# A change to a kernel

A Trainium2 kernel in raw Bass. Each change is traced through the code before it is run; then its result is given, and at the end why.

## The inputs

The reference program's inputs, by name, type and shape:

~~~text
x: float32 [16, 128, 128]
ctx_1024: float32 [16, 128, 128]
L0_attn_Wq: float32 [128, 128]
L0_attn_Wk: float32 [128, 128]
L0_attn_Wv: float32 [128, 128]
L0_xattn_Wq: float32 [128, 128]
L0_xattn_bq: float32 [128]
L0_xattn_Wk: float32 [128, 128]
L0_xattn_bk: float32 [128]
L0_xattn_Wv: float32 [128, 128]
L0_xattn_bv: float32 [128]
L0_xattn_Wo: float32 [128, 128]
L0_xattn_bo: float32 [128]
L0_ffn_router_w: float32 [8, 128]
L0_ffn_expert_weights: float32 [8, 128, 128]
~~~

## The kernel

This version passes the check below. Parts that the changes do not touch are left out, as marked.

~~~python
from contextlib import ExitStack
import numpy as np
import concourse.bass as bass
from concourse import mybir
from concourse.alu_op_type import AluOpType as ALU
ACT = mybir.ActivationFunctionType
AX = mybir.AxisListType
F32 = mybir.dt.float32
BF16 = mybir.dt.bfloat16
B, N, C = 16, 128, 128
H, D = 16, 8
E = 8
GB = 4
NG = B // GB
TW = GB * N
HALF = H // 2
TERMS = 6
ROWS = TERMS * 2 * D
DEPTH = ROWS + 4
SELF, CONTEXT, CROSS, FFN = "self", "context", "cross", "ffn"
Q, K, CONTEXT_K = range(3)
EPS = 1e-5
class Step:
    def __init__(self, i, c, per=4):
        self.i, self.c, self.per = i, c, per
    def __add__(self, k):
        return Step(self.i, self.c + k, self.per)
    def count(self, per=1, more=0):
        static = per * self.c + more
        return static if self.i is None else self.i * (per * self.per) + static
    def turn(self, per=1, more=0):
        static = per * (self.c // 4) + more
        return static if self.i is None else self.i * per + static
    def slot(self, n):
        return self.c % n
    def ring(self):
        group = self.c // 4
        return group % 2 if self.i is None else (self.i + group) % 2
def build(nc, x, ctx_in, wq1, wk1, wv1, wq2, bq2, wk2, bk2, wv2, bv2, wo2, bo2, router, experts,
          constants, out):
    with ExitStack() as stack:
        def sb(name, shape, dt=F32):
            return stack.enter_context(nc.sbuf_tensor(name, shape, dt))
        def sem(name):
            return stack.enter_context(nc.semaphore(name))
        ps01 = stack.enter_context(nc.psum_tensor("ps01", [128, 2, 512], F32))
        ps23 = stack.enter_context(nc.psum_tensor("ps23", [128, 2, 512], F32))
        ps4 = stack.enter_context(nc.psum_tensor("ps4", [128, 512], F32))
        ps5 = stack.enter_context(nc.psum_tensor("ps5", [128, 512], F32))
        ps6 = stack.enter_context(nc.psum_tensor("ps6", [128, 512], F32))
        ps7 = stack.enter_context(nc.psum_tensor("ps7", [128, 512], F32))
        constants_s = sb("constants_s", [128, 5, 128])
        ident_s, order_s, rotate_s, cos_s, sin_s = (constants_s[:, n, :] for n in range(5))
        ident_b = sb("ident_b", [128, 128], BF16)
        raw = sb("raw", [128, 7, 128])
        wt = sb("wt", [128, 9, 128])
        Q1, RQ1, K1, RK1, V1, Q2, K2, V2, O2 = range(9)
        bqk_raw, bqk = sb("bqk_raw", [128, 2]), sb("bqk", [128, 2])
        brow = sb("brow", [1, 2, 128])
        bvo = sb("bvo", [128, 2, 128])
        ones_row = sb("ones_row", [1, 128])
        router_raw, router_t = sb("router_raw", [E, 128]), sb("router_t", [128, E])
        experts_s = sb("experts_s", [128, E, 128])
        minus_ones = sb("minus_ones", [2, HALF * TW], BF16)
        falling = sb("falling", [128, E])
        minus_half = sb("minus_half", [128, B])
        zeros = sb("zeros", [128, HALF * D])
        hid = sb("hid", [128, B, C])
        context = sb("context", [128, B, C])
        stats = sb("stats", [128, B, 6])
        mean, rstd = sb("mean", [128, B]), sb("rstd", [128, B])
        ln_a, ln_b, ln_c, ln_d, ln_e, ln_f = (sb(f"ln_{n}", [128, B]) for n in "abcdef")
        xh = sb("xh", [128, GB, C])
        xg = sb("xg", [128, GB, C])
        xts = [sb(f"xt{q}", [128, TW]) for q in range(2)]
        xt = xts[0]
        rope_a = [sb(f"rope_a{o}", [128, TW]) for o in range(2)]
        rope_b = [sb(f"rope_b{o}", [128, TW]) for o in range(2)]
        full = [sb(f"full{o}", [128, TW]) for o in range(2)]
        rest = [sb(f"rest{o}", [128, TW]) for o in range(2)]
        part = [sb(f"part{o}", [128, 3, B * N], BF16) for o in (Q, K, CONTEXT_K)]
        vall = sb("vall", [128, B, C])
        qst = sb("qst", [128, 2, HALF, TW], BF16)
        kst = sb("kst", [128, 2, 2, HALF, TW], BF16)
        smax = [sb(f"smax{q}", [128, 2, HALF]) for q in range(2)]
        shift = [sb(f"shift{q}", [128, 2, 2, HALF], BF16) for q in range(2)]
        shift_t = [sb(f"shift_t{q}", [4 * HALF, N], BF16) for q in range(2)]
        probs = [sb(f"probs{q}", [128, 2, 2, 4, N]) for q in range(2)]
        vpad = [sb(f"vpad{q}", [128, HALF, 2, 32]) for q in range(2)]
        ot = [sb(f"ot{q}", [128, 2, N]) for q in range(2)]
        rsum = [sb(f"rsum{q}", [128, H]) for q in range(2)]
        att = [sb(f"att{q}", [128, H, D]) for q in range(2)]
        att_t = [sb(f"att_t{q}", [128, N]) for q in range(2)]
        xt_all = vall
        gate = sb("gate", [128, B, E])
        gbias = sb("gbias", [128, B])
        g_l, g_p, g_w, g_q, g_r = (sb(f"g_{n}", [128, B, E]) for n in "lpwqr")
        g_first = [sb(f"g_first{k}", [128, B, E]) for k in range(2)]
        g_s = sb("g_s", [128, 7, B])
        xe = [sb(f"xe{q}", [128, N]) for q in range(2)]
        term = [[sb(f"term{q}{h}", [128, C]) for h in range(2)] for q in range(2)]
        terms, sums = [sb(f"terms{q}", [128, C]) for q in range(2)], [sb(f"sums{q}", [128, C]) for q in range(2)]
        acc = [[sb(f"acc{q}{h}", [128, C]) for h in range(2)] for q in range(2)]
        scratch = [nc.dram_tensor(f"scratch{o}", [TERMS, 128, B * N], BF16).ap() for o in (Q, K, CONTEXT_K)]
        const_in, self_weights_in, weights_in, x_first, x_in, ctx_in_done, experts_in = (
            sem(n) for n in ("const_in", "self_weights_in", "weights_in", "x_first", "x_in", "ctx_in_done", "experts_in"))
        pool_const, dve_const, kst_zero, w_ps, w_sb, fill_out = (
            sem(n) for n in ("pool_const", "dve_const", "kst_zero", "w_ps", "w_sb", "fill_out"))
        x_stats = sem("x_stats")
        ln_step = {k: sem(f"ln_step_{k}") for k in (SELF, CROSS, FFN)}
        rstd_done = {k: sem(f"rstd_done_{k}") for k in (SELF, CROSS, FFN)}
        PROJECT = ("xh_done",
                   "x_ps",
                   "x_sb",
                   "proj",
                   "q_read", "k_read",
                   "q_full", "k_full",
                   "part1", "rest", "part2", "part3",
                   "v_sb")
        BIASED = ("xh_done", "x_ps", "x_sb", "proj",
                  "full",
                  "part1", "rest", "part2", "part3",
                  "v_sb")
        ATTEND = ("s_ps", "max_done",
                  "shift_hi", "shift_done", "shift_ps", "shift_sb",
                  "r_ps", "exp_done",
                  "vpad_done", "pv",
                  "ot_sb", "ot_ps",
                  "rsum_done", "att_done",
                  "att_ps", "att_sb", "y_ps", "bias_done",
                  "hid_done", "stat_done")
        S = {(ph, n): sem(f"{ph}_{n}") for ph, names in ((SELF, PROJECT + ATTEND), (CONTEXT, BIASED[1:]), (CROSS, BIASED[:-1] + ATTEND))
             for n in names}
        parts_out = {(ph, g): sem(f"{ph}_parts_out{g}")
                     for ph in (SELF, CONTEXT, CROSS) for g in range(NG)}
        stack_in = {(ph, j): sem(f"{ph}_stack_in{j}") for ph in (SELF, CROSS) for j in range(2)}
        shift_in = {(ph, q): sem(f"{ph}_shift_in{q}") for ph in (SELF, CROSS) for q in range(4)}
        (f_xh, f_xps, f_xsb, f_logits, f_exp, f_link, f_gate,
         f_xe, f_y, f_acc, f_term, f_terms, f_sums, f_result, f_out) = (
            sem(f"ffn_{n}") for n in ("xh", "x_ps", "x_sb", "logits", "exp", "link", "gate",
                                      "xe", "y", "acc", "term", "terms", "sums", "result", "out"))
        def need(eng, s, value):
            if not (isinstance(value, int) and value <= 0):
                eng.wait_ge(s, value)
        def groups(eng, body):
            body(Step(None, 0, 1), True)
            with eng.Fori(1, NG - 1) as i:
                body(Step(i, 0, 1), True)
            body(Step(None, NG - 1, 1), False)
        def steps(eng, body):
            for c in range(-2, GB):
                body(Step(None, c))
            with eng.Fori(1, NG - 1) as i:
                for c in range(GB):
                    body(Step(i, c))
            for c in range(B - GB, B + 4):
                body(Step(None, c))
        def tiles(eng, expert):
            for c in range(GB):
                expert(Step(None, c))
            with eng.Fori(1, NG - 1) as i:
                for c in range(GB):
                    expert(Step(i, c))
            for c in range(B - GB, B):
                expert(Step(None, c))
        def drain(ph, t, prepare):
            if ph == SELF and t.i is None and B <= t.c < B + NG - 1:
                prepare(CROSS, Step(None, t.c - B, 1))
        def live(b):
            return b.i is not None or 0 <= b.c < B
        def of_group(t, g):
            return t[:, bass.ds(g.count(GB), GB)]
        def batches(ap):
            return ap.rearrange("p (b n) -> p b n", b=GB)
        def part_of(o, n, g):
            return part[o][:, n, bass.ds(g.count(TW), TW)]
        block = stack.enter_context(nc.Block())
        @block.sync
        def _(sp):
            sp.dma_start(constants_s[:, :, :], constants.rearrange("k r c -> r k c")).then_inc(const_in, 16)
            for n, w in enumerate((wq1, wk1, wv1, wq2, wk2, wv2, wo2)):
                sp.dma_start(raw[:, n, :], w).then_inc(self_weights_in if n < 3 else weights_in, 16)
            for n, v in enumerate((bq2, bk2)):
                sp.dma_start(bqk_raw[:, n:n + 1], v.rearrange("(c a) -> c a", a=1)).then_inc(weights_in, 16)
            for n, v in enumerate((bv2, bo2)):
                sp.dma_start(brow[:, n, :], v.rearrange("(a c) -> a c", a=1)).then_inc(weights_in, 16)
            sp.dma_start(router_raw[:, :], router).then_inc(weights_in, 16)
            sp.dma_start(context[:, :, :], ctx_in.rearrange("b n c -> n b c")).then_inc(ctx_in_done, 16)
            sp.dma_start(experts_s[:, :, :], experts.rearrange("e h o -> h e o")).then_inc(experts_in, 16)
            sp.wait_ge(pool_const, 1)
            sp.wait_ge(kst_zero, 3)
            for a in range(2):
                sp.dma_start(kst[ROWS + 2 * a:ROWS + 2 * a + 2, :, a, :, :].rearrange("r q p n -> r q (p n)"),
                             minus_ones[:, :].unsqueeze(1).broadcast_to([2, 2, HALF * TW])).then_inc(fill_out, 16)
            def store_parts(ph, o, g, runs=range(3)):
                tokens = slice(g * TW, (g + 1) * TW)
                done = 2 * g + 1 + o if ph == SELF else g + 1
                sp.wait_ge(S[ph, "part2"], done)
                sp.wait_ge(S[ph, "part3"], done)
                for n in runs:
                    first, terms = ((0, 3), (3, 2), (5, 1))[n]
                    src = part[Q][:, 0:terms, tokens] if o == Q else part[o][:, n:n + 1, tokens].broadcast_to(
                        [128, terms, TW])
                    sp.dma_start(scratch[o][first:first + terms, :, tokens].rearrange("t c n -> c t n"), src).then_inc(
                        parts_out[ph, g], 16)
            def places(b):
                return slice(b * N, (b + 2) * N), b // GB % 2, slice(b % GB * N, (b % GB + 2) * N)
            def load_q(ph, b):
                tokens, ring, own = places(b)
                sp.dma_start(qst[0:ROWS, ring, :, own],
                             scratch[Q].rearrange("t (r p) n -> (t r) p n", p=HALF)[:, :, tokens]).then_inc(
                    stack_in[ph, b % GB // 2], 16)
            def load_k(ph, b):
                tokens, ring, own = places(b)
                src = scratch[K if ph == SELF else CONTEXT_K].rearrange("t (d a p) n -> a (t d) p n", a=2, p=HALF)
                for a in range(2):
                    sp.dma_start(kst[a:ROWS:2, ring, a, :, own], src[a, :, :, tokens]).then_inc(stack_in[ph, b % GB // 2], 16)
            def attend(ph):
                for b in range(-1, B + 1):
                    if 0 <= b < B:
                        sp.wait_ge(S[ph, "shift_sb"], b + 1)
                        sp.dma_start(qst[ROWS:DEPTH, b // GB % 2, :, N * (b % GB):N * (b % GB) + N], shift_t[b % 2][:, :]).then_inc(
                            shift_in[ph, b % 4], 16)
                    if ph == CROSS and 0 <= b < 3 * 2:
                        store_parts(CROSS, Q, 2 + b // 3, (b % 3,))
                    if ph == SELF and 0 <= b - 2 < 3 * NG:
                        store_parts(CONTEXT, CONTEXT_K, (b - 2) // 3, ((b - 2) % 3,))
                    ahead = b + 4
                    if ahead >= GB and ahead % 2 == 0 and ahead < B:
                        if ahead % GB == 0:
                            sp.wait_ge(parts_out[ph, ahead // GB], 16 * (6 if ph == SELF else 3))
                        need(sp, S[ph, "r_ps"], 4 * (b - 2))
                        load_q(ph, ahead)
                        load_k(ph, ahead)
            for g in range(NG):
                store_parts(SELF, Q, g)
                store_parts(SELF, K, g)
                if g == 1:
                    sp.wait_ge(parts_out[SELF, 0], 16 * 6)
                    sp.wait_ge(fill_out, 16 * 2)
                    for b in (0, 2):
                        load_q(SELF, b)
                        load_k(SELF, b)
            attend(SELF)
            for g in range(NG):
                sp.wait_ge(parts_out[CONTEXT, g], 16 * 3)
            sp.wait_ge(S[SELF, "r_ps"], 4 * B)
            load_k(CROSS, 0)
            load_k(CROSS, 2)
            store_parts(CROSS, Q, 0)
            sp.wait_ge(parts_out[CROSS, 0], 16 * 3)
            load_q(CROSS, 0)
            load_q(CROSS, 2)
            store_parts(CROSS, Q, 1)
            attend(CROSS)
            for g in range(NG):
                own = slice(GB * g, GB * (g + 1))
                sp.wait_ge(f_result, GB * (g + 1))
                sp.dma_start(out[own].rearrange("b n c -> n b c"), hid[:, own, :]).then_inc(f_out, 16)
            sp.wait_ge(f_out, 16 * NG)
        @block.tensor
        def _(pe):
            pe.wait_ge(const_in, 16)
            pe.wait_ge(self_weights_in, 16 * 3)
            for n, (src, order) in enumerate(((0, order_s), (0, rotate_s), (1, order_s), (1, rotate_s), (2, ident_s))):
                last = pe.matmul(ps01[:, n // 4, 128 * (n % 4):128 * (n % 4) + 128], raw[:, src, :], order, start=True, stop=True)
            last.then_inc(w_ps, 1)
            pe.wait_ge(w_sb, 1)
            def prepare_weights():
                pe.wait_ge(weights_in, 16 * 9)
                pe.wait_ge(dve_const, 2)
                for n, order in enumerate((order_s, order_s, ident_s, ident_s)):
                    pe.matmul(ps6[:, 128 * n:128 * n + 128], raw[:, 3 + n, :], order, start=True, stop=True)
                pe.matmul(ps7[:, 0:2], order_s, bqk_raw[:, :], start=True, stop=True)
                pe.matmul(ps7[:, 8:8 + E], router_raw[:, :], ident_s[0:E, 0:E], start=True, stop=True)
                pe.matmul(ps7[:, 128:384], ones_row[:, :], brow[:, :, :].rearrange("a b c -> a (b c)"),
                          start=True, stop=True).then_inc(w_ps, 1)
            def turn(ph, g):
                if ph == CONTEXT:
                    pe.wait_ge(ctx_in_done, 16)
                else:
                    pe.wait_ge(S[ph, "xh_done"], g.count(1, 1))
                need(pe, S[ph, "x_sb"], g.count(1))
                for j in range(GB):
                    last = pe.transpose(ps5[:, N * j:N * j + N],
                                        context[:, g.count(GB, j), :] if ph == CONTEXT else
                                        (xh, xg)[g.c % 2 if ph == CROSS else 0][:, j, :], ident_s)
                last.then_inc(S[ph, "x_ps"], 1)
            def values(ps, xt, w_v, signal):
                for j in range(GB):
                    last = pe.matmul(ps[:, C * j:C * j + C], xt[:, N * j:N * j + N], wt[:, w_v, :], start=True, stop=True)
                last.then_inc(signal, 1)
            def project_self(g, more):
                if not more:
                    prepare_weights()
                pe.wait_ge(S[SELF, "x_sb"], g.count(1, 1))
                for ps, read, w, w_rotated in ((ps01, "q_read", Q1, RQ1), (ps23, "k_read", K1, RK1)):
                    need(pe, S[SELF, read], g.count(1))
                    pe.matmul(ps[:, 0], wt[:, w, :], xt[:, :], start=True, stop=True)
                    pe.matmul(ps[:, 1], wt[:, w_rotated, :], xt[:, :], start=True, stop=True).then_inc(S[SELF, "proj"], 1)
                need(pe, S[SELF, "v_sb"], g.count(1))
                values(ps4, xt, V1, S[SELF, "proj"])
                turn(*((SELF, g + 1) if more else (CONTEXT, Step(None, 0, 1))))
            def project(ph, g):
                pe.wait_ge(S[ph, "x_sb"], g + 1)
                if ph == CONTEXT and g == 0:
                    pe.wait_ge(w_sb, 2)
                    pe.wait_ge(S[SELF, "k_read"], NG)
                    pe.wait_ge(S[SELF, "v_sb"], NG)
                need(pe, S[ph, "full"], g - 1)
                ps, weight = (ps01, Q2) if ph == CROSS else (ps23, K2)
                pe.matmul(ps[:, g % 2], wt[:, weight, :], xts[g % 2][:, :], start=True, stop=True).then_inc(S[ph, "proj"], 1)
                if ph == CONTEXT:
                    need(pe, S[CONTEXT, "v_sb"], g - 1)
                    values((ps4, ps6)[g % 2], xts[g % 2], V2, S[CONTEXT, "proj"])
            def attend(ph):
                for read in (((SELF, "q_read"), (CONTEXT, "full"), (CONTEXT, "v_sb")) if ph == SELF else
                             ((CROSS, "full"),)):
                    pe.wait_ge(S[read], NG)
                def scores(b, u, a):
                    q, own = b.ring(), slice(N * b.slot(4), N * b.slot(4) + N)
                    if u == 0 and a == 0:
                        if b.slot(2) == 0:
                            pe.wait_ge(stack_in[ph, b.slot(4) // 2], b.turn(48, 48))
                    need(pe, S[ph, "max_done"], b.count(4, 2 * u + a - 1))
                    for p in range(4 * u, 4 * u + 4):
                        last = pe.matmul(ps01[:, a, N * (p % 4):N * (p % 4) + N], qst[0:ROWS, q, p, own], kst[0:ROWS, q, a, p, own],
                                         start=True, stop=True)
                    last.then_inc(S[ph, "s_ps"], 1)
                def shifted(b, u, a):
                    q, own = b.ring(), slice(N * b.slot(4), N * b.slot(4) + N)
                    if u == 0 and a == 0:
                        pe.wait_ge(shift_in[ph, b.slot(4)], b.turn(16, 16))
                    need(pe, S[ph, "exp_done"], b.count(4, 2 * u + a - 1))
                    for p in range(4 * u, 4 * u + 4):
                        last = pe.matmul(ps23[:, a, N * (p % 4):N * (p % 4) + N], kst[0:DEPTH, q, a, p, own], qst[0:DEPTH, q, p, own],
                                         start=True, stop=True)
                    last.then_inc(S[ph, "r_ps"], 1)
                def weigh(b, r):
                    if r == 0:
                        pe.wait_ge(S[ph, "exp_done"], b.count(4, 4))
                        pe.wait_ge(S[ph, "vpad_done"], b.count(1, 1))
                        need(pe, S[ph, "ot_sb"], b.count(1))
                    for s in range(2):
                        for j in range(4):
                            p = 2 * j + s
                            last = pe.matmul(ps4[32 * j:32 * j + 32, N * r:N * r + N], vpad[b.slot(2)][:, 4 * r + j, s, :],
                                             probs[b.slot(2)][:, p // 4, r, p % 4, :], start=(s == 0), stop=(s == 1),
                                             tile_position=(0, 32 * j))
                    if r == 1:
                        last.then_inc(S[ph, "pv"], 1)
                def step(t):
                    if live(t + 2):
                        scores(t + 2, 0, 0)
                        scores(t + 2, 0, 1)
                    if live(t):
                        shifted(t, 0, 0)
                        shifted(t, 0, 1)
                    b = t + 1
                    if live(b):
                        pe.wait_ge(S[ph, "shift_done"], b.count(1, 1))
                        need(pe, S[ph, "shift_sb"], b.count(1))
                        pe.transpose(ps5[0:4 * HALF, 0:N // 2].bitcast(BF16),
                                     shift[b.slot(2)][:, :, :, :].rearrange("n a s p -> n (a s p)"),
                                     ident_b[:, :]).then_inc(S[ph, "shift_ps"], 1)
                    b = t + -2
                    if live(b):
                        pe.wait_ge(S[ph, "ot_sb"], b.count(1, 1))
                        need(pe, S[ph, "att_done"], b.count(1))
                        for r in range(2):
                            last = pe.transpose(ps6[:, N * r:N * r + N], ot[b.slot(2)][:, r, :], ident_s)
                        last.then_inc(S[ph, "ot_ps"], 1)
                    b = t + -3
                    if ph == CROSS and live(b):
                        pe.wait_ge(S[ph, "att_done"], b.count(1, 1))
                        need(pe, S[ph, "hid_done"], b.count(1))
                        pe.transpose(ps7[:, 0:N], att[b.slot(2)][:, :, :].rearrange("n h d -> n (h d)"),
                                     ident_s).then_inc(S[ph, "att_ps"], 1)
                    if live(t + -1):
                        weigh(t + -1, 0)
                    if live(t + 2):
                        scores(t + 2, 1, 0)
                        scores(t + 2, 1, 1)
                    if live(t):
                        shifted(t, 1, 0)
                        shifted(t, 1, 1)
                    b = t + -3
                    if ph == CROSS and live(b):
                        pe.wait_ge(S[ph, "att_sb"], b.count(1, 1))
                        pe.matmul(ps7[:, N:N + C], att_t[b.slot(2)][:, :], wt[:, O2, :], start=True,
                                  stop=True).then_inc(S[ph, "y_ps"], 1)
                    if live(t + -1):
                        weigh(t + -1, 1)
                for c in range(-2, B + 4):
                    step(Step(None, c))
                    if ph == SELF and B < c < B + NG - 1:
                        project(CROSS, c - B - 1)
                    drain(ph, Step(None, c), turn)
                    if ph == CROSS and c > B:
                        front(c - B - 1)
            def front(g):
                if g < NG:
                    pe.wait_ge(f_xh, g + 1)
                    if g == 0:
                        pe.wait_ge(S[CROSS, "max_done"], 4 * B)
                    if g >= 2:
                        pe.wait_ge(f_xsb, g - 1)
                    for j in range(GB):
                        last = pe.transpose((ps5[:, :], ps01[:, 0])[g % 2][:, N * j:N * j + N], (xh, xg)[g % 2][:, j, :],
                                            ident_s)
                    last.then_inc(f_xps, 1)
                if g >= 1:
                    pe.wait_ge(f_xsb, g)
                    for b in range(GB * (g - 1), GB * g):
                        last = pe.matmul(ps01[:, 1, E * b:E * b + E], xt_all[:, b, :], router_t[:, :], start=True, stop=True)
                    if g == NG:
                        last.then_inc(f_logits, 1)
            turn(SELF, Step(None, 0, 1))
            groups(pe, project_self)
            for g in range(NG):
                if g < NG - 1:
                    turn(CONTEXT, Step(None, g + 1, 1))
                project(CONTEXT, g)
            attend(SELF)
            project(CROSS, NG - 2)
            turn(CROSS, Step(None, NG - 1, 1))
            project(CROSS, NG - 1)
            attend(CROSS)
            for g in range(NG - 1, NG + 1):
                front(g)
            def expert(b):
                y = (ps23, ps01)[b.slot(2)]
                pe.wait_ge(f_xe, b.count(1, 1))
                if b.i is None and b.c == 1:
                    pe.wait_ge(f_link, 2)
                need(pe, f_acc, b.count(6, -6))
                need(pe, f_term, b.count(2, -2))
                for h, first in enumerate((0, 3, 6)):
                    bank = (y[:, 0], y[:, 1], (ps4, ps6)[b.slot(2)][:, :])[h]
                    count = (3, 3, 2)[h]
                    last = pe.matmul(bank[:, 0:count * C], xe[b.slot(2)][:, :],
                                     experts_s[:, first:first + count, :].rearrange("h e o -> h (e o)"), start=True, stop=True)
                last.then_inc(f_y, 1)
            pe.wait_ge(experts_in, 16)
            tiles(pe, expert)
        @block.scalar
        def _(act):
            act.dma_start(hid[:, 0:GB, :], x[0:GB].rearrange("b n c -> n b c")).then_inc(x_first, 16)
            act.dma_start(hid[:, GB:B, :], x[GB:B].rearrange("b n c -> n b c")).then_inc(x_in, 16)
            act.wait_ge(w_ps, 1)
            nc.scalar.copy(wt[:, 0:4, :].rearrange("i n o -> i (n o)"), ps01[:, 0])
            nc.scalar.copy(wt[:, 4, :], ps01[:, 1, 0:128]).then_inc(w_sb, 1)
            def copy_weights():
                act.wait_ge(w_ps, 2)
                nc.scalar.copy(wt[:, 5:9, :].rearrange("i n o -> i (n o)"), ps6[:, :])
                nc.scalar.copy(bqk[:, :], ps7[:, 0:2])
                nc.scalar.copy(router_t[:, :], ps7[:, 8:8 + E])
                nc.scalar.copy(bvo[:, :, :].rearrange("n a c -> n (a c)"), ps7[:, 128:384]).then_inc(w_sb, 1)
                act.wait_ge(w_sb, 2)
            def copy_inputs(ph, g):
                act.wait_ge(S[ph, "x_ps"], g.count(1, 1))
                need(act, S[ph, "proj"], g.count(3) if ph == SELF else
                     {CONTEXT: 2, CROSS: 1}[ph] * (g.c - 1))
                nc.scalar.copy(xts[0 if ph == SELF else g.c % 2][:, :], ps5[:, :]).then_inc(S[ph, "x_sb"], 1)
            def project_self(g, more):
                for o, whole in ((Q, "q_full"), (K, "k_full")):
                    act.wait_ge(S[SELF, whole], g.count(1, 1))
                    nc.scalar.copy(part_of(o, 0, g), full[o][:, :]).then_inc(S[SELF, "part1"], 1)
                    if o == Q:
                        act.wait_ge(S[SELF, "proj"], g.count(3, 3))
                        nc.scalar.copy(of_group(vall, g), batches(ps4[:, :])).then_inc(S[SELF, "v_sb"], 1)
                        if more:
                            copy_inputs(SELF, g + 1)
                        else:
                            copy_weights()
                            copy_inputs(CONTEXT, Step(None, 0, 1))
                for o in (Q, K):
                    act.wait_ge(S[SELF, "rest"], g.count(2, o + 1))
                    nc.scalar.copy(part_of(o, 1, g), rest[o][:, :]).then_inc(S[SELF, "part2"], 1)
            def project(ph, g):
                o = Q if ph == CROSS else CONTEXT_K
                if ph == CONTEXT and g < NG - 1:
                    copy_inputs(ph, Step(None, g + 1, 1))
                if g < NG:
                    act.wait_ge(S[ph, "full"], g + 1)
                    nc.scalar.copy(part_of(o, 0, Step(None, g, 1)), full[g % 2][:, :]).then_inc(S[ph, "part1"], 1)
                last = g if ph == CROSS else g - 1
                if last >= 0:
                    act.wait_ge(S[ph, "rest"], last + 1)
                    nc.scalar.copy(part_of(o, 1, Step(None, last, 1)), rest[last % 2][:, :]).then_inc(S[ph, "part2"], 1)
            def attend(ph):
                def exponentials(b, u):
                    for a in range(2):
                        act.wait_ge(S[ph, "r_ps"], b.count(4, 2 * u + a + 1))
                        if u == 0:
                            need(act, S[ph, "pv"], b.count(1, -1))
                        nc.scalar.activation(probs[b.slot(2)][:, u, a, :, :].rearrange("m p n -> m (p n)"), ps23[:, a, :],
                                             ACT.Exp, scale=D ** -0.5).then_inc(S[ph, "exp_done"], 1)
                def step(t):
                    b = t + 1
                    if live(b):
                        act.wait_ge(S[ph, "shift_ps"], b.count(1, 1))
                        old = b + -2
                        if live(old):
                            act.wait_ge(shift_in[ph, old.slot(4)], old.turn(16, 16))
                        nc.scalar.copy(shift_t[b.slot(2)][:, :], ps5[0:4 * HALF, 0:N // 2].bitcast(BF16)).then_inc(
                            S[ph, "shift_sb"], 1)
                    if live(t):
                        exponentials(t, 0)
                    b = t + -3
                    if ph == CROSS and live(b):
                        act.wait_ge(S[ph, "att_ps"], b.count(1, 1))
                        need(act, S[ph, "y_ps"], b.count(1, -1))
                        nc.scalar.copy(att_t[b.slot(2)][:, :], ps7[:, 0:N]).then_inc(S[ph, "att_sb"], 1)
                    if live(t):
                        exponentials(t, 1)
                    b = t + -1
                    if live(b):
                        act.wait_ge(S[ph, "pv"], b.count(1, 1))
                        need(act, S[ph, "ot_ps"], b.count(1, -1))
                        nc.scalar.copy(ot[b.slot(2)][:, :, :].rearrange("c r n -> c (r n)"), ps4[:, 0:2 * N]).then_inc(
                            S[ph, "ot_sb"], 1)
                    drain(ph, t, copy_inputs)
                    if ph == CROSS and t.i is None and t.c > B:
                        front(t.c - B - 1)
                steps(act, step)
            def front(g):
                act.wait_ge(f_xps, g + 1)
                nc.scalar.copy(xt_all[:, GB * g:GB * (g + 1), :].rearrange("c b n -> c (b n)"),
                               (ps5[:, :], ps01[:, 0])[g % 2]).then_inc(f_xsb, 1)
# ... lines 531 to 543 left out
            def copy_tile(b):
                need(act, f_y, b.count(1, -1))
                nc.scalar.copy(xe[b.slot(2)][:, :], xt_all[:, b.count(), :]).then_inc(f_xe, 1)
            def expert(b):
                if not (b.i is None and b.c >= B - 1):
                    copy_tile(b + 1)
                act.wait_ge(f_y, b.count(1, 1))
                if b.i is None and b.c == 0:
                    act.wait_ge(f_gate, 1)
                need(act, f_result, b.count(1, -1))
                for h in range(2):
                    nc.scalar.activation(term[b.slot(2)][h][:, :], (ps4, ps6)[b.slot(2)][:, C * h:C * h + C], ACT.Copy,
                                         scale=gate[:, b.count(), 6 + h:7 + h]).then_inc(f_term, 1)
            act.wait_ge(f_xsb, NG)
# ... lines 558 to 560 left out
        def _(dve):
            nc.vector.memset(ones_row[:, :], 1.0).then_inc(dve_const, 1)
            nc.vector.memset(kst[:, 0, :, :, :], 0.0).then_inc(kst_zero, 1)
            def take_stats(first, end):
                for b in range(first, end):
                    nc.vector.bn_stats(stats[:, b, :], hid[:, b, :]).then_inc(x_stats, 1)
# ... lines 567 to 579 left out
            def inputs(k, g):
                dve.wait_ge(rstd_done[k], g.count(1, 1))
                need(dve, S[k, "x_ps"], g.count(1) if k == SELF else g.c - 1)
                for j in range(GB):
                    b = g.count(GB, j)
                    last = nc.vector.tensor_scalar((xh, xg)[g.c % 2 if k == CROSS else 0][:, j, :], hid[:, b, :],
                                                   mean[:, bass.ds(b, 1)], rstd[:, bass.ds(b, 1)], ALU.subtract, ALU.mult)
                last.then_inc(S[k, "xh_done"], 1)
            def project(ph, g):
                ps, n, per = (ps01, 0, 1) if ph == CROSS else (ps23, 1, 2)
                dve.wait_ge(S[ph, "proj"], per * g + 1)
                need(dve, S[ph, "rest"], g - 1)
                nc.vector.tensor_scalar(full[g % 2][:, :], ps[:, g % 2], bqk[:, n:n + 1], None, ALU.add).then_inc(
                    S[ph, "full"], 1)
                if ph == CONTEXT:
                    dve.wait_ge(S[ph, "proj"], 2 * g + 2)
                    nc.vector.tensor_tensor(context[:, GB * g:GB * g + GB, :], batches((ps4, ps6)[g % 2][:, :]),
                                            bvo[:, 0:1, :].broadcast_to([128, GB, C]), ALU.add).then_inc(S[ph, "v_sb"], 1)
            def subtract_first(g):
                dve.wait_ge(S[CROSS, "part1"], g + 1)
                need(dve, S[CROSS, "part2"], g - 1)
                need(dve, S[CROSS, "part3"], g - 1)
                nc.vector.tensor_tensor(rest[g % 2][:, :], full[g % 2][:, :], part[Q][:, 0, TW * g:TW * (g + 1)],
                                        ALU.subtract).then_inc(S[CROSS, "rest"], 1)
            def project_self(g, more):
# ... lines 605 to 607 left out
                sin_g = sin_s.unsqueeze(1).broadcast_to([128, GB, N])
                for o, (ps, read, whole) in enumerate(((ps01, "q_read", "q_full"), (ps23, "k_read", "k_full"))):
                    dve.wait_ge(S[SELF, "proj"], g.count(3, o + 1))
                    need(dve, S[SELF, whole], g.count(1))
                    nc.vector.tensor_tensor(batches(rope_a[o][:, :]), batches(ps[:, 0]), cos_g, ALU.mult)
                    nc.vector.tensor_tensor(batches(rope_b[o][:, :]), batches(ps[:, 1]), sin_g, ALU.mult).then_inc(S[SELF, read], 1)
                    dve.wait_ge(S[SELF, read], g.count(1, 1))
                    need(dve, S[SELF, "rest"], g.count(2, o - 1))
                    nc.vector.tensor_tensor(full[o][:, :], rope_a[o][:, :], rope_b[o][:, :], ALU.add).then_inc(S[SELF, whole], 1)
            def attend(ph):
                def maxima(b, u):
                    if u == 0:
                        need(dve, S[ph, "shift_done"], b.count(1, -1))
                    for a in range(2):
                        dve.wait_ge(S[ph, "s_ps"], b.count(4, 2 * u + a + 1))
                        nc.vector.tensor_reduce(smax[b.slot(2)][:, a, 4 * u:4 * u + 4],
                                                ps01[:, a, :].rearrange("n (p m) -> n p m", p=4), AX.X,
                                                ALU.max).then_inc(S[ph, "max_done"], 1)
                def step(t):
                    if live(t + 2):
                        maxima(t + 2, 0)
                    b = t + -2
                    if live(b):
                        q = b.slot(2)
                        heads = ps6[:, 0:2 * N].rearrange("n (h e) -> n h e", h=H)
                        dve.wait_ge(S[ph, "ot_ps"], b.count(1, 1))
                        nc.vector.reciprocal(rsum[q][:, :].unsqueeze(2), heads[:, :, D:D + 1]).then_inc(S[ph, "rsum_done"], 1)
                        dve.wait_ge(S[ph, "rsum_done"], b.count(1, 1))
                        need(dve, S[ph, "hid_done" if ph == SELF else "att_ps"], b.count(1, -1))
                        nc.vector.tensor_tensor(att[q][:, :, :], heads[:, :, 0:D],
                                                rsum[q][:, :].unsqueeze(2).broadcast_to([128, H, D]),
                                                ALU.mult).then_inc(S[ph, "att_done"], 1)
                    if live(t + 2):
                        maxima(t + 2, 1)
                    b = t + -3
                    if ph == CROSS and live(b):
                        dve.wait_ge(S[ph, "y_ps"], b.count(1, 1))
                        dve.wait_ge(S[ph, "bias_done"], b.count(1, 1))
                        nc.vector.tensor_tensor(hid[:, b.count(), :], ps7[:, N:N + C], hid[:, b.count(), :],
                                                ALU.add).then_inc(S[ph, "hid_done"], 1)
                    b = t + (-3 if ph == SELF else -4)
                    if live(b):
                        dve.wait_ge(S[ph, "hid_done"], b.count(1, 1))
                        nc.vector.bn_stats(stats[:, b.count(), :], hid[:, b.count(), :]).then_inc(S[ph, "stat_done"], 1)
                    if t.i is None and t.c == B - 1:
                        layernorm(S[ph, "stat_done"], CROSS if ph == SELF else FFN, 0, B - GB)
                    if ph == SELF and t.i is None and t.c == B + 2:
                        project(CROSS, 0)
                    drain(ph, t, inputs)
                    if ph == CROSS and t.i is None and B <= t.c < B + NG - 1:
                        front(t.c - B)
                steps(dve, step)
            def front(g):
                dve.wait_ge(rstd_done[FFN], g + 1)
                if g >= 2:
                    dve.wait_ge(f_xps, g - 1)
                for j in range(GB):
                    b = GB * g + j
                    last = nc.vector.tensor_scalar((xh, xg)[g % 2][:, j, :], hid[:, b, :], mean[:, b:b + 1], rstd[:, b:b + 1],
                                                   ALU.subtract, ALU.mult)
                last.then_inc(f_xh, 1)
# ... lines 669 to 696 left out
                def link(ins):
                    links.append(ins)
                    ins.then_inc(f_link, 1)
                    dve.wait_ge(f_link, len(links))
                def spread(k):
                    return g_s[:, k, :].unsqueeze(2).broadcast_to([128, B, E])
# ... lines 703 to 729 left out
            def expert(b):
                q, k = b.slot(2), b.count()
                dve.wait_ge(f_y, b.count(1, 1))
                if b.c == 0 and b.i is None:
                    dve.wait_ge(f_gate, 1)
                need(dve, f_result, b.count(1, -1))
# ... lines 736 to 751 left out
        def _(pool):
# ... lines 753 to 755 left out
            def root(k, *of):
                for g in of:
                    own = slice(GB * g, GB * (g + 1))
                    pool.wait_ge(ln_step[k], 14 if g >= (1 if k == SELF else NG - 1) else 7)
                    nc.gpsimd.tensor_tensor(rstd[:, own], ln_f[:, own], minus_half[:, own], ALU.pow).then_inc(rstd_done[k], 1)
            def project_self(g, more):
                for o in (Q, K):
                    pool.wait_ge(S[SELF, "part1"], g.count(2, o + 1))
                    need(pool, S[SELF, "part2"], g.count(2, o - 1))
                    need(pool, S[SELF, "part3"], g.count(2, o - 1))
                    nc.gpsimd.tensor_tensor(rest[o][:, :], full[o][:, :], part_of(o, 0, g), ALU.subtract).then_inc(
                        S[SELF, "rest"], 1)
                for o in (Q, K):
                    pool.wait_ge(S[SELF, "part2"], g.count(2, o + 1))
                    pool.wait_ge(S[SELF, "rest"], g.count(2, o + 1))
                    nc.gpsimd.tensor_tensor(part_of(o, 2, g), rest[o][:, :], part_of(o, 1, g), ALU.subtract).then_inc(
                        S[SELF, "part3"], 1)
            def project(g):
                if g < NG:
                    pool.wait_ge(S[CONTEXT, "part1"], g + 1)
                    need(pool, S[CONTEXT, "part2"], g - 1)
                    need(pool, S[CONTEXT, "part3"], g - 1)
                    nc.gpsimd.tensor_tensor(rest[g % 2][:, :], full[g % 2][:, :], part_of(CONTEXT_K, 0, Step(None, g, 1)),
                                            ALU.subtract).then_inc(S[CONTEXT, "rest"], 1)
                if g >= 1:
                    third_part(CONTEXT, CONTEXT_K, g - 1)
            def third_part(ph, o, g):
                pool.wait_ge(S[ph, "rest"], g + 1)
                pool.wait_ge(S[ph, "part2"], g + 1)
                nc.gpsimd.tensor_tensor(part_of(o, 2, Step(None, g, 1)), rest[g % 2][:, :], part_of(o, 1, Step(None, g, 1)),
                                        ALU.subtract).then_inc(S[ph, "part3"], 1)
            def attend(ph):
                pool.wait_ge(S[SELF if ph == SELF else CONTEXT, "v_sb"], NG)
                pool.wait_ge(S[ph, "xh_done"], NG)
                def step(t):
                    b = t
                    if live(b):
                        need(pool, S[ph, "pv"], b.count(1, -1))
                        values = (vall if ph == SELF else context)[:, b.count(), :].rearrange("m (j s d) -> m j s d", s=2, d=D)
                        for s in range(2):
                            last = nc.gpsimd.tensor_tensor(vpad[b.slot(2)][:, :, s, 2 * D * s:2 * D * s + D], values[:, :, s, :],
                                                           zeros[:, :].rearrange("n (j d) -> n j d", j=HALF), ALU.add)
                        last.then_inc(S[ph, "vpad_done"], 1)
                    b = t + -2
                    if live(b):
                        row = hid[:, b.count(), :]
                        if ph == SELF:
                            pool.wait_ge(S[ph, "att_done"], b.count(1, 1))
                            nc.gpsimd.tensor_tensor(row, att[b.slot(2)][:, :, :].rearrange("n h d -> n (h d)"), row,
                                                    ALU.add).then_inc(S[ph, "hid_done"], 1)
                        else:
                            nc.gpsimd.tensor_tensor(row, bvo[:, 1, :], row, ALU.add).then_inc(S[ph, "bias_done"], 1)
                    b = t + 2
                    if live(b):
                        q = b.slot(2)
                        pool.wait_ge(S[ph, "max_done"], b.count(4, 4))
                        need(pool, S[ph, "shift_ps"], b.count(1, -1))
                        nc.gpsimd.tensor_tensor(shift[q][:, :, 0, :], smax[q][:, :, :],
                                                zeros[:, 0:H].rearrange("n (a p) -> n a p", a=2), ALU.add).then_inc(S[ph, "shift_hi"], 1)
                        pool.wait_ge(S[ph, "shift_hi"], b.count(1, 1))
                        nc.gpsimd.tensor_tensor(shift[q][:, :, 1, :], smax[q][:, :, :], shift[q][:, :, 0, :],
                                                ALU.subtract).then_inc(S[ph, "shift_done"], 1)
                    if t.i is None and B - 1 <= t.c < B + NG - 2:
                        root(CROSS if ph == SELF else FFN, t.c - B + 1)
                steps(pool, step)
# ... lines 821 to 847 left out
            def expert(b):
                (s0, s1), (t0, t1), q = acc[b.slot(2)], term[b.slot(2)], b.slot(2)
                pool.wait_ge(f_term, b.count(2, 2))
                need(pool, f_result, b.count(1, -1))
                nc.gpsimd.tensor_tensor(terms[q][:, :], t0[:, :], t1[:, :], ALU.add).then_inc(f_terms, 1)
                pool.wait_ge(f_acc, b.count(6, 6))
                nc.gpsimd.tensor_tensor(sums[q][:, :], s0[:, :], s1[:, :], ALU.add).then_inc(f_sums, 1)
                pool.wait_ge(f_terms, b.count(1, 1))
                pool.wait_ge(f_sums, b.count(1, 1))
                nc.gpsimd.tensor_tensor(hid[:, b.count(), :], terms[q][:, :], sums[q][:, :], ALU.add).then_inc(f_result, 1)
            tiles(pool, expert)
NAMES = ["x", "ctx_1024", "L0_attn_Wq", "L0_attn_Wk", "L0_attn_Wv", "L0_xattn_Wq", "L0_xattn_bq", "L0_xattn_Wk",
# ... lines 860 to 879 left out
def kernel(**inputs):
    import concourse.bacc as bacc
    from concourse.bass_utils import run_bass_kernel_spmd as run
    nc = bacc.Bacc("TRN2", target_bir_lowering=False, num_devices=1)
    arrays, args = {}, []
    for name, a in [(n, np.ascontiguousarray(inputs[n])) for n in NAMES] + list(shape_constants().items()):
        arrays[f"in_{name}"] = a
        args.append(nc.dram_tensor(f"in_{name}", a.shape, mybir.dt.from_np(a.dtype), kind="ExternalInput").ap())
    args.append(nc.dram_tensor("out", (B, N, C), F32, kind="ExternalOutput").ap())
    build(nc, *args)
    r = run(nc, [arrays], core_ids=[0])
    return r.results[0]["out"]
~~~

## The check

Each version is built for the chip and then run in the instruction-level simulator with its race detector on. The run must end, and the outputs must be finite and agree with the reference within bounds. A version can fail by a data race, a semaphore race, a deadlock, NaN or inf, wrong values, a read of memory that it has not written, or a refusal by the build. The simulator fills memory that was never written with NaN and refuses most reads of bytes that still belong to an earlier tile. The race detector takes semaphore waits and drains, with what follows from them, as order. Queue order serves between TensorE's matmuls and transposes, except in the row-tile case below; on another engine it does not order a compute instruction's write after an earlier compute instruction's read, whatever the distance. It also counts as data races, when nothing orders them, two engines on one PSUM bank and 32-partition quadrant, reads included; two matmuls from different row tiles of one tiling mode into one bank and quadrant; and two Pool instructions in which different Q7 cores both read or both write the same 16 partitions, the cores being counted from each operand's start partition. A wait on an engine's compute instruction covers its earlier compute instructions. Most reads of SBUF or PSUM bytes last written under another tensor's name are refused, padding included.

## Change 1, to the kernel above

~~~diff
--- before.py
+++ after.py
@@ -216,13 +216,10 @@
                 for a in range(2):
                     sp.dma_start(kst[a:ROWS:2, ring, a, :, own], src[a, :, :, tokens]).then_inc(stack_in[ph, b % GB // 2], 16)
             def attend(ph):
-                for b in range(-1, B + 1):
-                    if 0 <= b < B:
-                        sp.wait_ge(S[ph, "shift_sb"], b + 1)
-                        sp.dma_start(qst[ROWS:DEPTH, b // GB % 2, :, N * (b % GB):N * (b % GB) + N], shift_t[b % 2][:, :]).then_inc(
-                            shift_in[ph, b % 4], 16)
-                    if ph == CROSS and 0 <= b < 3 * 2:
-                        store_parts(CROSS, Q, 2 + b // 3, (b % 3,))
+                for b in range(B):
+                    sp.wait_ge(S[ph, "shift_sb"], b + 1)
+                    sp.dma_start(qst[ROWS:DEPTH, b // GB % 2, :, N * (b % GB):N * (b % GB) + N], shift_t[b % 2][:, :]).then_inc(
+                        shift_in[ph, b % 4], 16)
                     if ph == SELF and 0 <= b - 2 < 3 * NG:
                         store_parts(CONTEXT, CONTEXT_K, (b - 2) // 3, ((b - 2) % 3,))
                     ahead = b + 4
~~~

### Trace

1. The diff has one hunk, in the sync engine's `attend(ph)`.
 - The loop goes from `range(-1, B + 1)` to `range(B)`, and the guard `if 0 <= b < B` goes, so the `shift_sb` wait and the `shift_t` DMA into `qst[ROWS:DEPTH, ...]` run on every trip.
 - The `store_parts(CROSS, Q, 2 + b // 3, (b % 3,))` call and its condition go. It touched `part[Q]`, `scratch[Q]`, `S[CROSS, "part2"]`, `S[CROSS, "part3"]` and `parts_out[CROSS, 2]` and `[CROSS, 3]`.
 - The CONTEXT store and the look-ahead loads keep their text.

2. Loop bounds: did trips b = -1 and b = 16 do any work? At b = -1 the guard was false and the CONTEXT test had b - 2 = -3. There `ahead` = 3, which fails `ahead >= GB`. At b = 16 the guard was false, b - 2 = 14 is not below 3 * NG = 12, and `ahead` = 20 fails `ahead < B`. Both trips were empty. The CONTEXT stores run for b = 2 to 13, all inside `range(16)`, giving groups 0 to 3 with three runs each. Every `parts_out[CONTEXT, g]` still reaches 48.

3. Shift DMA: for b = 0 to 15 it waits for `shift_sb` >= b + 1 and adds 16 to `shift_in[ph, b % 4]`. For b = 0, 7 and 15 the values are 1, 8 and 16, as in the guarded form. SELF `attend` is therefore the same sequence of instructions; the removed store was conditioned on `ph == CROSS`.

4. Removed store: which sync lines now write CROSS Q parts? After SELF come `store_parts(CROSS, Q, 0)` and `store_parts(CROSS, Q, 1)`. Each issues three DMAs with `.then_inc(parts_out[ph, g], 16)`, so `parts_out[CROSS, 0]` and `[CROSS, 1]` reach 48. Before the change, b = 0, 1, 2 gave runs 0, 1, 2 of group 2, and b = 3, 4, 5 those of group 3. No other printed line increments `parts_out[CROSS, 2]` or `[CROSS, 3]`. `store_parts` is local to the sync block, whose body is printed in full.

5. Who waits on those two semaphores? In `attend(CROSS)`: `if ahead % GB == 0: sp.wait_ge(parts_out[ph, ahead // GB], 16 * (6 if ph == SELF else 3))`.
 - b = 0: `ahead` = 4, wait for `parts_out[CROSS, 1]` >= 48. Group 1 was stored just before, so it is met. `load_q` and `load_k` for batch 4 add 16 + 32 = 48 to `stack_in[CROSS, 0]`, taking it to 96.
 - b = 2: `ahead` = 6, no parts wait. `need(S[CROSS, "r_ps"], 0)` emits nothing, and `stack_in[CROSS, 1]` reaches 96.
 - b = 4: the shift DMA for batch 4 is issued, then `ahead` = 8 waits for `parts_out[CROSS, 2]` >= 48. The count stays at 0.

6. Could another engine release that wait? The scalar engine writes part 0 and part 1 of `part[Q]`, and their signals are `part1` and `part2`, not `parts_out`. The sync queue therefore stops at b = 4 and issues neither the shift DMA of batch 5 nor anything later.

7. Following the stop to the others: the tensor engine at step t = 5 runs `scores(7, ...)`, whose stack data arrived at b = 2, then `shifted(5, 0, 0)`. That waits for `shift_in[CROSS, 1]` >= `b.turn(16, 16)`, which is 16 * 1 + 16 = 32. Batch 1 gave 16, so it stays short. The scalar engine then lacks `r_ps` for batch 5, and the later phases never produce `f_result`. This is a standstill across engines.

8. Does an unordered access come before it? The removed waits on `part2` >= 3 and >= 4 guarded only the removed reads of `part[Q]`. The batch 4 and 6 loads read group 1 tokens of `scratch[Q]`, ordered by the wait for 48 at b = 0. The Trainium skill's DMA page says that only the full completion count shows the data has landed, and three DMAs times 16 is that full count. The ring-1 slots being overwritten were last read by SELF `shifted`, and `sp.wait_ge(S[SELF, "r_ps"], 4 * B)` covers all 64 groups. No new race is opened.

9. Would stale Q parts give wrong numbers instead? Batches 8 to 15 would read SELF's old data in `scratch[Q]`, but the wait at b = 4 stands in front of `load_q(CROSS, 8)`, so that read is never issued. The left-out compute lines have no bearing on the sync queue's increments.

10. Weighing: the bounds clean-up is harmless, while dropping the CROSS stores leaves a wait for 48 on a semaphore that nothing raises. That is certain on every schedule and met before any stale read. The forecast is a hang in cross attention at sync trip b = 4.

Verdict before the run: it deadlocks (chance of passing: 2 in 100).

### Result

The version deadlocked.

~~~text
DeadlockException: Deadlock detected!
simulate(): machine quiescent with 6 timeline(s) still parked — deadlock:
  The program has branches, so an instruction said to be still to come may never run.
  Core 0: SP is stuck at I-252 (EventSemaphore, just before kernel.py:210): cross_parts_out2 (Sem201) is 0 and must be >= 48. Nothing found on this core adds to it.
  Core 0: ACT is stuck at I-3337 (RegisterAlu, just before kernel.py:503): cross_shift_ps (Sem175) is 6 and must be >= 7. PE I-1924 (Matmult, kernel.py:360) would add 1, but comes 10 instructions after I-1912, where PE is stuck; 9 more instructions would add to it.
  Core 0: PL is stuck at I-5545 (RegisterAlu, just before kernel.py:810): cross_max_done (Sem172) is 30 and must be >= 32. DVE I-4327 (TensorReduce, kernel.py:620) adds 1 on each pass of its loop, and DVE is stuck in that loop at I-4388; 23 more instructions would add to it.
  Core 0: PE is stuck at I-1912 (EventSemaphore, just before kernel.py:333): cross_shift_in1 (Sem212) is 16 and must be >= 32. SP I-257 (DMACopy, kernel.py:221) would add 16, but comes 4 instructions after I-252, where SP is stuck; 2 more instructions would add to it.
  Core 0: DVE is stuck at I-4388 (Reciprocal, kernel.py:631): cross_ot_ps (Sem182) is 3 and must be >= 4. PE I-1928 (Matmult, kernel.py:368) would add 1, but comes 13 instructions after I-1912, where PE is stuck; 12 more instructions would add to it.
~~~

## Trying a fix

Step 5 of the trace found this fault: `cross_parts_out2` is 0 and must be >= 48, with SP parked at I-252 for `ahead` = 8. The PE line, 16 against 32 on `cross_shift_in1`, is step 7's consequence. The repair must supply the six CROSS stores again.

~~~diff
--- before.py
+++ after.py
@@ -221,4 +221,6 @@
                     sp.dma_start(qst[ROWS:DEPTH, b // GB % 2, :, N * (b % GB):N * (b % GB) + N], shift_t[b % 2][:, :]).then_inc(
                         shift_in[ph, b % 4], 16)
+                    if ph == CROSS and b < 3 * 2:
+                        store_parts(CROSS, Q, 2 + b // 3, (b % 3,))
                     if ph == SELF and 0 <= b - 2 < 3 * NG:
                         store_parts(CONTEXT, CONTEXT_K, (b - 2) // 3, ((b - 2) % 3,))
~~~

Trips 0 to 2 store group 2 and trips 3 to 5 group 3, so `parts_out[CROSS, 2]` is given 48 before the wait at b = 4, and `parts_out[CROSS, 3]` before that at b = 8. The clean `range(B)` loop stays; its dropped trips were empty. Order, waits and counts equal those of the passing kernel, so no second fault is expected and the remaining risk is very small. Chance of passing: 98 in 100.

The patched version passed the check.

The pass confirms that the missing CROSS stores were the fault and that `range(B)` needs no guard; the patched version was not run on a chip. The patch cures the fault with the kernel's own order and gives up only the change's removal of the stores. Both groups could likely be stored beside `store_parts(CROSS, Q, 1)`, before `attend(CROSS)`; that was not run, and it rests partly on left-out lines, among them the calls that produce the CROSS `part2` and `part3`.

## Why change 1 failed

A wait can pass only if enough increments for that very index are issued without depending on the wait. The rule comes from the code and the message. Before the change, the trips b = 0 to 5 supplied those of groups 2 and 3 in the same queue, ahead of their waits. A chip would be harmed: the Trainium skill's page on debugging hangs lists unsatisfiable semaphore waits as a cause of kernel hangs (not run).

The trace in hindsight. The forecast before the run was right, and by the true cause: steps 4 and 5 decided it, and they hold. Step 7's "scalar engine then lacks `r_ps` for batch 5" is true, but not where ACT parks: in step t = 5 ACT first waits for `shift_ps` of batch 6. Step 2's empty trips and step 3's values 1, 8 and 16 recount correctly, and the patched version, which keeps `range(B)`, passed. The sync block is printed whole, but other engines have left-out lines; that none of these adds to `cross_parts_out2` is shown by the message: "Nothing found on this core adds to it". The stop came before the stale read that step 9 considered.

To carry over. When a change removes an instruction with its `then_inc`, list every wait on that semaphore and count, for each index, the increments left that do not themselves depend on the wait.
